# A change to a kernel

A Trainium2 kernel in raw Bass. Each change is traced through the code before it is run; then its result is given, and at the end why.

## The inputs

From the reference program:

~~~python
kernel_name = 'mk_xattn_seq_d4_seqx_r8_2d4f05'
~~~

The reference program's inputs, by name, type and shape:

~~~text
x: float32 [8, 256, 128]
ctx_768: float32 [8, 64, 96]
L0_xattn_wq1: float32 [128, 1024]
L0_xattn_wk1: float32 [128, 1024]
L0_xattn_wv1: float32 [128, 1024]
L0_xattn_wo1: float32 [1024, 128]
L0_xattn_bo1: float32 [128]
L0_xattn_wq2: float32 [128, 1024]
L0_xattn_wk2: float32 [96, 1024]
L0_xattn_wv2: float32 [96, 1024]
L0_xattn_wo2: float32 [1024, 128]
L0_xattn_bo2: float32 [128]
L0_xattn_w_ff1: float32 [128, 1024]
L0_xattn_b_ff1: float32 [1024]
L0_xattn_w_ff2: float32 [512, 128]
L0_xattn_b_ff2: float32 [128]
L0_xattn_g1: float32 [128]
L0_xattn_b1: float32 [128]
L0_xattn_g2: float32 [128]
L0_xattn_b2: float32 [128]
L0_xattn_g3: float32 [128]
L0_xattn_b3: float32 [128]
L1_xattn_Wq: float32 [128, 128]
L1_xattn_Wk: float32 [128, 96]
L1_xattn_Wv: float32 [128, 96]
L1_xattn_Wo: float32 [128, 128]
L1_xattn_bo: float32 [128]
L2_xattn_pre_w1: float32 [96, 128]
L2_xattn_pre_w2: float32 [128, 128]
L2_xattn_norm_w: float32 [4, 128]
L2_xattn_in_proj_w: float32 [4, 512, 128]
L2_xattn_conv_w: float32 [4, 256, 4]
L2_xattn_conv_b: float32 [4, 256]
L2_xattn_x_proj_w: float32 [4, 40, 256]
L2_xattn_dt_proj_w: float32 [4, 256, 8]
L2_xattn_dt_proj_b: float32 [4, 256]
L2_xattn_A_log: float32 [4, 256, 16]
L2_xattn_D_param: float32 [4, 256]
L2_xattn_out_proj_w: float32 [4, 128, 256]
L2_xattn_final_norm_w: float32 [128]
L3_xattn_ln1_g: float32 [128]
L3_xattn_ln1_b: float32 [128]
L3_xattn_ln2_g: float32 [128]
L3_xattn_ln2_b: float32 [128]
L3_xattn_ln3_g: float32 [128]
L3_xattn_ln3_b: float32 [128]
L3_xattn_Wq1: float32 [128, 1024]
L3_xattn_Wk1: float32 [128, 1024]
L3_xattn_Wv1: float32 [128, 1024]
L3_xattn_Wo1: float32 [1024, 128]
L3_xattn_bo1: float32 [128]
L3_xattn_Wq2: float32 [128, 1024]
L3_xattn_Wk2: float32 [96, 1024]
L3_xattn_Wv2: float32 [96, 1024]
L3_xattn_Wo2: float32 [1024, 128]
L3_xattn_bo2: float32 [128]
L3_xattn_Wff1: float32 [128, 1024]
L3_xattn_bff1: float32 [1024]
L3_xattn_Wff2: float32 [512, 128]
L3_xattn_bff2: float32 [128]
~~~

## The kernel

This version passes the check below. Parts that the changes do not touch are left out, as marked.

~~~python
from contextlib import ExitStack
import concourse.bass as bass
from concourse import mybir
F32 = mybir.dt.float32
F32R = mybir.dt.float32r
ALU = mybir.AluOpType
ACT = mybir.ActivationFunctionType
AX = mybir.AxisListType
P = 128
BATCH, TOKENS, DIM = 8, 256, 128
CTX, CTX_DIM = 64, 96
SEQ = CTX + TOKENS
HEADS = 16
PAIRS = HEADS // 2
FF = 512
STATES, DT_RANK, CONV = 16, 8, 4
INNER = 2
# ... lines 18 to 24 stand in the diff
W_DT, W_X_COLS = 192, 448
V_ALOG, V_CONVB, V_D, V_NORM, V_COLS = 0, 32, 34, 36, 37
DEEP = 4
SPLIT = 6
def program(nc, ins, out):
    ctx = ExitStack()
    with ctx:
        def sb(name, shape, dt=F32):
            return ctx.enter_context(nc.sbuf_tensor(name, shape, dt))
        def sem(name):
            return ctx.enter_context(nc.semaphore(name))
        resid = sb("resid", [P, BATCH, SEQ])
        mean_w = sb("mean_w", [P, P])
        ident = sb("ident", [P, P])
        sel = sb("sel", [P, 32, P], F32R)
        ctxT = sb("ctxT", [CTX_DIM, BATCH * CTX])
        small = sb("small", [P, 64])
        wk1 = sb("wk1", [P, PAIRS, P])
        bq1 = sb("bq1", [P, PAIRS, 2 * P])
        wv1 = sb("wv1", [P, 2 * BANK])
        wo1 = sb("wo1", [P, PAIRS, P])
        wk2 = sb("wk2", [P, PAIRS, CTX_DIM])
        bq2 = sb("bq2", [P, PAIRS, 2 * P])
        wv2 = sb("wv2", [P, PAIRS, CTX_DIM])
        bo2 = sb("bo2", [P, PAIRS, 2 * P])
        wf1 = sb("wf1", [P, 2 * FF])
        wf2 = sb("wf2", [P, 4, P])
        pre1 = sb("pre1", [CTX_DIM, P])
        pre2 = sb("pre2", [P, P])
        conv_w = sb("conv_w", [P, CONV, 2 * P])
        w_z = sb("w_z", [P, 2 * P])
        w_x = sb("w_x", [P, W_X_COLS])
        w_o = sb("w_o", [P, 2 * P])
# ... lines 58 to 63 stand in the diff
        vo2 = sb("vo2", [CTX_DIM, HEADS, P])
        raw_w = m1[:].rearrange("p h c -> p (h c)")[:, 0:2 * P]
        raw_taps = m1[:].rearrange("p h c -> p (h c)")[:, 2 * P:2 * P + CONV * 2 * P].rearrange("p (k c) -> p k c", k=CONV)
        arena = sb("arena", [P, ARENA])
        class Arena:
            def __init__(self):
                self.at = 0
            def take(self, cols, parts=P):
                a = arena[0:parts, self.at:self.at + cols]
                self.at += cols
                assert self.at <= ARENA, self.at
                return a
        ps = ctx.enter_context(nc.psum_tensor("ps", [P, 8, BANK], F32))
# ... lines 77 to 79 left out
        const = phase("const", "pool mean ident sel self_zero")
        SELF = ("fold_full fold_free xb kq kq0 kq1 s_full max exp rinv scaled misc_full misc_free "
                "pt_full0 pt_full1 pt_free0 pt_free1 av ot fold_done")
        CROSS = ("foldm_full foldm_a foldm_d kx_full kx_a kx_d ctxb v_full v_free xb s_full max sub exp sum rinv scaled "
                 "pt_full0 pt_full1 pt_free0 pt_free1 y_full resid")
        FFN = "g_full g_free a_full gelu ff y_full resid"
        LN = "mean cent sq var lnv rstd xhat done"
        ph = {}
        def instances(name, signals, who):
            sems = phase(name, signals)
            for k, (n, folds) in enumerate(who):
                ph[n] = dict(first=(k == 0), seqs=BATCH * k, folds=folds, **sems)
        instances("self", SELF, [("self0", 0), ("self3", PAIRS)])
        instances("cross", CROSS, [("cross0", 0), ("cross1", 16), ("cross3", 24)])
        instances("ff", FFN, [("ff0", 0), ("ff3", 0)])
        ln = phase("ln", LN)
        for k, n in enumerate(("ln01", "ln02", "ln03", "ln31", "ln32", "ln33")):
# ... lines 97 to 103 stand in the diff
               "bo1": 18, "final": 19, "bf01": 20, "bf31": 28}
        def vec(name, n=1, at=0):
            c = VEC[name] + at
            return small[:, c:c + n]
        def tokens(b, n=1):
            if n == 1:
                return resid[:, bass.ds(b, 1), CTX:SEQ].rearrange("p a t -> p (a t)")
            return resid[:, b:b + n, CTX:SEQ]
        block = ctx.enter_context(nc.Block())
        def ln_buffers():
# ... lines 114 to 116 left out
            sq = a.take(4 * BANK).rearrange("p (c t) -> p c t", t=BANK)
            return xn, cent, sq
        def ln_tensor(pe, s, before):
            xn, cent, sq = ln_buffers()
            if before:
                pe.wait_ge(*before)
            for c in range(4):
                nc.tensor.matmul(ps[:, c, :], mean_w[:], tokens(2 * c, 2), start=True, stop=True).then_inc(s["mean"], 1)
            for c in range(4):
                pe.wait_ge(s["sq"], s["k"] + c + 1)
                nc.tensor.matmul(ps[:, 4 + c, :], mean_w[:], sq[:, c, :], start=True, stop=True).then_inc(s["var"], 1)
        def ln_scalar(act, s, before=None):
            xn, cent, sq = ln_buffers()
            for c in range(4):
                act.wait_ge(s["cent"], s["k"] + c + 1)
                nc.scalar.activation(sq[:, c, :], cent[:, c, :], ACT.Square).then_inc(s["sq"], 1)
            for c in range(4):
                act.wait_ge(s["var"], s["k"] + c + 1)
                nc.scalar.activation(ps[:, c, :], ps[:, 4 + c, :], ACT.Ln, bias=EPS).then_inc(s["lnv"], 1)
                act.wait_ge(s["lnv"], s["k"] + c + 1)
                nc.scalar.activation(ps[:, c, :], ps[:, c, :], ACT.Exp, scale=-0.5).then_inc(s["rstd"], 1)
        def ln_vector(dve, s, g, b):
            xn, cent, sq = ln_buffers()
            for c in range(4):
                dve.wait_ge(s["mean"], s["k"] + c + 1)
                nc.vector.tensor_tensor(cent[:, c, :].rearrange("p (a t) -> p a t", a=2), tokens(2 * c, 2),
                                        ps[:, c, :].rearrange("p (a t) -> p a t", a=2), ALU.subtract).then_inc(s["cent"], 1)
            for c in range(4):
                dve.wait_ge(s["rstd"], s["k"] + c + 1)
                nc.vector.scalar_tensor_tensor(cent[:, c, :], cent[:, c, :], vec(g), ps[:, c, :], ALU.mult, ALU.mult).then_inc(s["xhat"], 1)
                dve.wait_ge(s["xhat"], s["k"] + c + 1)
                nc.vector.tensor_scalar(xn[:, 2 * c:2 * c + 2, :].rearrange("p a t -> p (a t)"), cent[:, c, :], vec(b), None, ALU.add).then_inc(s["done"], 1)
# ... lines 149 to 162 left out
        def fold_copy(eng, copy, par, dst, groups, parts, full, freed, past, k, scale):
            pieces, n = fold_pieces(groups)
            dst = dst[:].rearrange("p h c -> p (h c)")
            for g, c in pieces:
                at = g * (HEADS // groups * P) + c
                if k % 2 == par:
                    eng.wait_ge(full, past + k + 1)
                    copy(dst[0:parts, at:at + n], ps[0:parts, k % 4, 0:n], scale).then_inc(freed[par], 1)
                k += 1
            return k
        def act_copy(o, i, scale=1.0):
            return nc.scalar.activation(o, i, ACT.Copy, scale=scale)
        def dve_copy(o, i, scale=1.0):
            return nc.vector.tensor_scalar(o, i, scale, None, ALU.mult) if scale != 1.0 else nc.vector.tensor_copy(o, i)
# ... lines 177 to 191 left out
        def self_tensor(pe, s, lnp, weights):
# ... lines 193 to 198 left out
            with pe.Fori(0, BATCH) as b:
                nb = b + s["seqs"]
                xb, kx, v, p, pt, ot = (B[n] for n in ("xb", "kx", "v", "p", "pt", "ot"))
                x_dyn = B["xn"][:, bass.ds(b, 1), :].rearrange("p a t -> p (a t)")
# ... lines 203 to 215 left out
                def scores(st):
# ... lines 217 to 219 left out
                    for i in range(2):
                        h = 4 * q + 2 * i
                        mm = nc.tensor.matmul(ps[:, 2 * t + i, :], xb[:, t * P:(t + 1) * P], kx[:, h:h + 2, :], start=True, stop=True)
                    mm.then_inc(s["s_full"], 1)
                def transposes(st):
                    q, t = divmod(st, 2)
                    pe.wait_ge(s["scaled"], nb * STEPS + (st + 1))
                    for f, (full, freed) in enumerate(((s["pt_full0"], s["pt_free0"]), (s["pt_full1"], s["pt_free1"]))):
                        pe.wait_ge(freed, nb * STEPS + (st + 1))
                        for i in range(2):
                            for j in range(2):
                                c = (2 * i + j) * P
                                mm = nc.tensor.transpose(ps[:, 4 + f, c:c + P], p[:, t, 2 * f + i, j * P:(j + 1) * P], ident[:])
                        mm.then_inc(full, 1)
                def head_outputs(q):
# ... lines 235 to 237 left out
                    for g in range(2):
                        for j in range(2):
                            for o in range(2):
                                h = 4 * q + 2 * g + o
                                mm = nc.tensor.matmul(ps[64 * o:64 * o + 64, 6, g * TOKENS:(g + 1) * TOKENS], v[:, j, h * 64:(h + 1) * 64],
# ... lines 243 to 245 left out
                for h in range(4):
                    mm = keys(h, ps[:, h // 2, (h % 2) * TOKENS:(h % 2 + 1) * TOKENS])
                mm.then_inc(s["kq"], 1)
                pe.wait_ge(s["exp"], nb * STEPS + STEPS)
                for h in range(4):
                    mm = keys(4 + h, ps[:, 2 + h // 2, (h % 2) * TOKENS:(h % 2 + 1) * TOKENS])
# ... lines 252 to 276 left out
                for g in range(PAIRS):
                    mm = nc.tensor.matmul(ps[:, 7, 0:TOKENS], wo1[:, g, :], ot[:, g, :], start=(g == 0), stop=(g == PAIRS - 1))
                mm.then_inc(s["misc_full"], 1)
        def self_scalar(act, s, lnp):
# ... lines 281 to 284 left out
            with act.Fori(0, BATCH) as b:
# ... lines 286 to 289 left out
                def exps(st):
                    q, t = divmod(st, 2)
                    act.wait_ge(s["max"], nb * STEPS + (st + 1))
                    for i in range(4):
                        e = nc.scalar.activation(p[:, t, i, :], ps[:, 2 * t + i // 2, (i % 2) * TOKENS:(i % 2 + 1) * TOKENS], ACT.Exp,
                                                 bias=B["max"][:, t, i:i + 1], accum_out=B["sum"][:, t, i:i + 1])
# ... lines 296 to 397 left out
        def cross_tensor(pe, s, groups, before, weights):
# ... lines 399 to 412 left out
            with pe.Fori(0, BATCH) as b:
                nb = b + s["seqs"]
                xb, kx, v, p, pt, ctxb = (B[n] for n in ("xb", "kx", "v", "p", "pt", "ctxb"))
                def values(k):
                    pe.wait_ge(s["v_free"], nb * 2 + (k + 1))
                    for o in range(2):
                        mm = nc.tensor.matmul(ps[64 * o:64 * o + 64, 7, :], ctxb, vo[:, 4 * k:4 * k + 4, o, :], start=True, stop=True, skip_group_check=True)
                    mm.then_inc(s["v_full"], 1)
                def scores(t):
                    pe.wait_ge(s["sub"], nb * 2 + (t + 1))
                    for i in range(2):
                        mm = nc.tensor.matmul(ps[:, 2 * t + i, :], xb[:, t * P:(t + 1) * P], kx[:, 8 * i:8 * i + 8, bass.ds(b * CTX, CTX)], start=True, stop=True)
                    mm.then_inc(s["s_full"], 1)
                def transposes(t):
                    pe.wait_ge(s["scaled"], nb * 2 + (t + 1))
                    for f, (full, freed) in enumerate(((s["pt_full0"], s["pt_free0"]), (s["pt_full1"], s["pt_free1"]))):
                        pe.wait_ge(freed, nb * 2 + (t + 1))
                        for i in range(4):
                            g = 4 * f + i
                            mm = nc.tensor.transpose(ps[:, 4 + f, i * P:(i + 1) * P], p[:, t, 2 * g:2 * g + 2, :].rearrange("p h j -> p (h j)"), ident[:])
# ... lines 433 to 445 left out
                for g in range(PAIRS):
                    mm = nc.tensor.matmul(ps[:, 6, 0:TOKENS], v[:, g, :], pt[:, g, :], start=(g == 0), stop=(g == PAIRS - 1))
                mm.then_inc(s["y_full"], 1)
        def cross_scalar(act, s, groups, scale):
            B = cross_buffers()
            k = fold_copy(act, act_copy, 0, m2, groups, CTX_DIM, s["foldm_full"], (s["foldm_a"], s["foldm_d"]), s["folds"], 0, scale)
            fold_copy(act, act_copy, 0, vo2, groups, CTX_DIM, s["foldm_full"], (s["foldm_a"], s["foldm_d"]), s["folds"], k, 1.0)
            for h in range(0, HEADS, 2):
                act.wait_ge(s["kx_full"], 2 * s["seqs"] + h + 1)
                act_copy(B["kx"][:, h, :], ps[:, h % 4, :]).then_inc(s["kx_a"], 1)
            with act.Fori(0, BATCH) as b:
                nb = b + s["seqs"]
                p, pt = B["p"], B["pt"]
                def exps(t):
                    act.wait_ge(s["sub"], nb * 2 + (t + 3))
                    e = p[:, t, :, :].rearrange("p h j -> p (h j)")
                    nc.scalar.activation(e, e, ACT.Exp).then_inc(s["exp"], 1)
                def turn(t):
                    act.wait_ge(s["pt_full1"], nb * 2 + (t + 1))
                    act_copy(pt[:, 4:8, t * P:(t + 1) * P], ps[:, 5, :].rearrange("p (g t) -> p g t", g=4)).then_inc(s["pt_free1"], 1)
                exps(0)
                act.wait_ge(s["v_full"], nb * 2 + 1)
                act_copy(B["v"][:, 0:4, :].rearrange("p g c -> p (g c)"), ps[:, 7, :]).then_inc(s["v_free"], 1)
                exps(1)
                act.wait_ge(s["v_full"], nb * 2 + 2)
                act_copy(B["v"][:, 4:8, :].rearrange("p g c -> p (g c)"), ps[:, 7, :]).then_inc(s["v_free"], 1)
                turn(0)
                turn(1)
        def cross_vector(dve, s, groups, scale, bias):
            B = cross_buffers()
            k = fold_copy(dve, dve_copy, 1, m2, groups, CTX_DIM, s["foldm_full"], (s["foldm_a"], s["foldm_d"]), s["folds"], 0, scale)
            fold_copy(dve, dve_copy, 1, vo2, groups, CTX_DIM, s["foldm_full"], (s["foldm_a"], s["foldm_d"]), s["folds"], k, 1.0)
            for h in range(1, HEADS, 2):
                dve.wait_ge(s["kx_full"], 2 * s["seqs"] + h + 1)
                dve_copy(B["kx"][:, h, :], ps[:, h % 4, :]).then_inc(s["kx_d"], 1)
            for c, n in ((s["v_free"], 1), (s["sub"], 2), (s["pt_free0"], 1), (s["pt_free1"], 1), (s["resid"], 1)) if s["first"] else ():
                dve.sem_inc(c, n)
            with dve.Fori(0, BATCH) as b:
# ... lines 484 to 486 left out
                def shift(t):
# ... lines 488 to 491 left out
                    nc.vector.tensor_tensor(p[:, t, :, :], sc, mx[:, t, :].unsqueeze(2).to_broadcast([P, HEADS, CTX]), ALU.subtract).then_inc(s["sub"], 1)
                def inverse(t):
                    dve.wait_ge(s["exp"], nb * 2 + (t + 1))
                    nc.vector.tensor_reduce(sm[:, t, :], p[:, t, :, :], AX.X, ALU.add).then_inc(s["sum"], 1)
                    dve.wait_ge(s["sum"], nb * 2 + (t + 1))
                    nc.vector.reciprocal(ri[:, t, :], sm[:, t, :]).then_inc(s["rinv"], 1)
                def turn(t):
                    dve.wait_ge(s["pt_full0"], nb * 2 + (t + 1))
                    dve_copy(pt[:, 0:4, t * P:(t + 1) * P], ps[:, 4, :].rearrange("p (g t) -> p g t", g=4)).then_inc(s["pt_free0"], 1)
# ... lines 501 to 507 left out
                nc.vector.scalar_tensor_tensor(tokens(b), ps[:, 6, 0:TOKENS], vec(bias), tokens(b), ALU.add, ALU.add).then_inc(s["resid"], 1)
        def xn_source(b):
            return cross_buffers()["xn"][:, bass.ds(b, 1), :].rearrange("p a t -> p (a t)")
        def cross_pool(pool, s, source, ready):
# ... lines 512 to 515 left out
            with pool.Fori(0, BATCH) as b:
                nb = b + s["seqs"]
                nc.gpsimd.tensor_copy(xb, source(b)).then_inc(s["xb"], 1)
                nc.gpsimd.tensor_copy(ctxb, ctxT[:, bass.ds(b * CTX, CTX)]).then_inc(s["ctxb"], 1)
                for t in range(2):
                    pool.wait_ge(s["rinv"], nb * 2 + (t + 1))
                    nc.gpsimd.tensor_tensor(p[:, t, :, :], p[:, t, :, :], B["rinv"][:, t, :].unsqueeze(2).to_broadcast([P, HEADS, CTX]),
                                            ALU.mult).then_inc(s["scaled"], 1)
# ... lines 524 to 530 left out
        def ff_tensor(pe, s, lnp, weights):
# ... lines 532 to 534 left out
            with pe.Fori(0, BATCH) as b:
                nb = b + s["seqs"]
                x_dyn = xn[:, bass.ds(b, 1), :].rearrange("p a t -> p (a t)")
# ... lines 538 to 544 left out
                pe.wait_ge(s["resid"], nb + 1)
                for m in range(4):
                    pe.wait_ge(s["ff"], nb * 4 + (m + 5))
                    mm = nc.tensor.matmul(ps[:, 6, 0:TOKENS], wf2[:, m, :], prod[:, m, :], start=(m == 0), stop=(m == 3))
                mm.then_inc(s["y_full"], 1)
        def ff_scalar(act, s, lnp, bias):
            xn, gel, prod = ff_buffers()
            act.wait_ge(*lnp["ready"])
            if s["first"]:
                act.sem_inc(s["gelu"], 4)
            with act.Fori(0, BATCH) as b:
                nb = b + s["seqs"]
                for m in range(4):
                    act.wait_ge(s["g_full"], nb * 4 + (m + 1))
                    act.wait_ge(s["ff"], nb * 4 + (m + 1))
                    nc.scalar.activation(gel[:, m, :], ps[:, m, 0:TOKENS], ACT.Gelu, bias=vec(bias, 1, 4 + m)).then_inc(s["gelu"], 1)
        def ff_vector(dve, s, bias, out_bias):
            xn, gel, prod = ff_buffers()
            if s["first"]:
                dve.sem_inc(s["ff"], 4)
            if s["first"]:
                dve.sem_inc(s["resid"], 1)
            with dve.Fori(0, BATCH) as b:
                nb = b + s["seqs"]
                for m in range(4):
                    dve.wait_ge(s["gelu"], nb * 4 + (m + 5))
                    dve.wait_ge(s["a_full"], nb * 4 + (2 * (m // 2) + 2))
                    nc.vector.scalar_tensor_tensor(prod[:, m, :], ps[:, 4 + m // 2, (m % 2) * TOKENS:(m % 2 + 1) * TOKENS], vec(bias, 1, m), gel[:, m, :],
                                                   ALU.add, ALU.mult).then_inc(s["ff"], 1)
                dve.wait_ge(s["y_full"], nb + 1)
                nc.vector.scalar_tensor_tensor(tokens(b), ps[:, 6, 0:TOKENS], vec(out_bias), tokens(b), ALU.add, ALU.add).then_inc(s["resid"], 1)
        def mamba_buffers():
            a = Arena()
# ... lines 578 to 584 stand in the diff
            for n in ("da", "h", "hc"):
                two(n, DEEP)
            B["csb"] = a.take(DEEP * SEQ).rearrange("p (s t) -> p s t", s=DEEP)
            for n in ("sq", "rs", "x96"):
                B[n] = a.take(SEQ)
            B["hn"] = a.take(CONV - 1 + SEQ)
            B["pe"] = whole(B["h"], 0)[:, 0:BATCH * CTX]
            B["pl"] = whole(B["h"], 1)[:, 0:BATCH * CTX]
            return B
        def whole(t, k=0):
            return t[:, k, :, :].rearrange("p i t -> p (i t)")
# ... lines 596 to 605 stand in the diff
            return resid[:, bass.ds(b, 1), :].rearrange("p a t -> p (a t)")
        def mamba_loop(eng, front, states, new_layer=None):
            for n in range(STATES):
                front(n, 0, 0, 0)
            states(0, SPLIT, 0, 0, 0, None, (1, 0, 1))
            def turn(l, b, last):
                k = b if isinstance(b, int) else 0
                g = l * BATCH + b
                def unit(j):
                    if isinstance(b, int) and k + j >= BATCH:
# ... lines 616 to 618 left out
            def run(l, b, par, last):
                g, one, two = turn(l, b, last)
                if new_layer is not None and one is not None and isinstance(b, int) and b == BATCH - 2 and not last:
                    new_layer(l + 1)
                states(SPLIT, STATES, g, l, par, None, one)
# ... lines 624 to 634 left out
                layer(l, False)
            layer(LAYERS - 1, True)
        def mamba_tensor(pe):
            B = mamba_buffers()
            pe.wait_ge(ld["pre"], 32)
            pe.wait_ge(*PREV)
            nc.tensor.matmul(ps[:, 6, :], pre1[:], ctxT[:], start=True, stop=True).then_inc(s["pre_full"], 1)
            pe.wait_ge(s["pre_t"], 1)
            nc.tensor.matmul(ps[:, 7, :], pre2[:], B["pe"], start=True, stop=True).then_inc(s["pre_full"], 1)
# ... lines 644 to 682 stand in the diff
            def reduce(n, g):
                if n == 0:
                    pe.wait_ge(s["y0"], g * 2 + 2)
                pe.wait_ge(s["hc"], g * STATES + (n + DEEP + 1))
                for i in range(2):
                    mm = nc.tensor.matmul(ps_y[:, i, :], ident[:], B["hc"][:, n % DEEP, i, :], start=(n == 0), stop=(n == STATES - 1), skip_group_check=True)
                mm.then_inc(s["yfull"], 1)
            def back(n, g, l, more):
                if n < 2:
                    reduce(STATES - 2 + n, g)
                if n == 4:
                    pe.wait_ge(s["w_o"], l * 16 + 16)
                    pe.wait_ge(s["yg"], g + 1)
                    if more:
                        pe.wait_ge(s["cev"], (g + 1) * STATES + (n + 2))
                    for i in range(2):
                        mm = nc.tensor.matmul(ps_c, w_o[:, i * P:(i + 1) * P], B["y"][:, 0, i, :], start=(i == 0), stop=(i == 1))
                    mm.then_inc(s["o_full"], 1)
                if n == 5 and more:
                    pe.wait_ge(s["resid"], g + (BATCH + 1))
            def states(lo, hi, g, l, p, before, ahead):
                for n in range(lo, hi):
                    if g is not None:
# ... lines 706 to 708 left out
                        if n + 1 < STATES:
# ... lines 710 to 712 left out
                    if g is not None:
                        if n >= 2:
                            reduce(n - 2, g)
                        for m in () if n == 4 and before is not None else (5, 6) if n == 5 and before is not None else (n + 1,) if n + 1 < STATES else ():
# ... lines 717 to 720 left out
        def mamba_scalar(act):
            B = mamba_buffers()
            act.wait_ge(s["pre_full"], 1)
            nc.scalar.activation(B["pe"], ps[:, 6, :], ACT.Exp, scale=-1.0).then_inc(s["pre_e"], 1)
            act.wait_ge(ld["mvec"], 16)
            nc.scalar.activation(nega[:], mvec[:].rearrange("p (l c) -> p l c", c=V_COLS)[:, :, V_ALOG:V_ALOG + 2 * STATES], ACT.Exp).then_inc(s["nega0"], 1)
            act.wait_ge(s["pre_l"], 1)
            nc.scalar.activation(B["pl"], B["pe"], ACT.Ln).then_inc(s["pre_s"], 1)
            act.wait_ge(s["pre_s"], 1)
            nc.scalar.activation(B["pl"], B["pl"], ACT.Exp, scale=-1.0).then_inc(s["pre_s"], 1)
            act.wait_ge(s["nega"], 1)
            def front(n, g, l, p):
# ... lines 733 to 779 stand in the diff
                    if ahead is not None:
                        front(n, ahead[0], ahead[1], (p + 1) % 2)
            mamba_loop(act, front, states)
        def mamba_vector(dve):
            B = mamba_buffers()
            dve.wait_ge(s["pre_e"], 1)
            nc.vector.tensor_scalar(B["pe"], B["pe"], 1e19, 1.0, ALU.min, ALU.add).then_inc(s["pre_l"], 1)
            dve.wait_ge(s["nega0"], 1)
            nc.vector.tensor_scalar(nega[:], nega[:], -1.0, None, ALU.mult).then_inc(s["nega"], 1)
            dve.wait_ge(s["pre_s"], 2)
            nc.vector.tensor_tensor(B["pe"], ps[:, 6, :], B["pl"], ALU.mult).then_inc(s["pre_t"], 1)
            dve.wait_ge(s["pre_full"], 2)
            nc.vector.memset(B["hn"][:, 0:CONV - 1], 0.0).then_inc(s["pre_done"], 1)
            nc.vector.memset(B["x96"][96:P, :], 1.0).then_inc(s["pre_done"], 1)
# ... lines 794 to 839 stand in the diff
                    for i in range(2):
                        nc.vector.scalar_tensor_tensor(B["y"][:, 0, i, :], B["xi"][:, p, i, :], layer_vector(l, V_D + i), ps_y[:, i, :], ALU.mult, ALU.add)\
                            .then_inc(s["y0"], 1)
                if n == 5:
                    dve.wait_ge(s["o_full"], g + 1)
                    nc.vector.tensor_tensor(slot_of(slot), slot_of(slot), ps_c, ALU.add).then_inc(s["resid"], 1)
            def states(lo, hi, g, l, p, before, ahead):
                for n in range(lo, hi):
                    if before is not None:
                        back(n, before[0], before[1], (p + 1) % 2, before[2])
                    if g is not None:
                        if n == 0:
# ... lines 852 to 860 stand in the diff
                    if ahead is not None:
                        front(n, ahead[0], ahead[1], (p + 1) % 2, ahead[2])
            mamba_loop(dve, lambda n, g, l, p: front(n, g, l, p, 0), states)
        def mamba_pool(pool):
# ... lines 865 to 872 stand in the diff
            def front(n, g, l, p, slot):
# ... lines 874 to 888 stand in the diff
            def back(n, g, p):
                if n == 3:
                    pool.wait_ge(s["y0"], g * 2 + 4)
                    pool.wait_ge(s["zs"], g + 1)
                    nc.gpsimd.tensor_tensor(whole(B["y"]), whole(B["y"]), whole(B["zs"], p), ALU.mult).then_inc(s["yg"], 1)
            def states(lo, hi, g, l, p, before, ahead):
                for n in range(lo, hi):
                    if before is not None:
                        back(n, before[0], (p + 1) % 2)
                    if g is not None:
                        pool.wait_ge(s["h"], g * STATES + (n + DEEP + 1))
                        pool.wait_ge(s["cev"], g * STATES + (n + 2))
                        pool.wait_ge(s["yfull"], g * STATES + (n + 1))
                        nc.gpsimd.tensor_tensor(B["hc"][:, n % DEEP], B["h"][:, n % DEEP], B["csb"][:, n % DEEP:n % DEEP + 1, :].to_broadcast([P, 2, SEQ]),
# ... lines 903 to 909 stand in the diff
        def final_tensor(pe):
            sq = arena[:, 0:4 * BANK].rearrange("p (c t) -> p c t", t=BANK)
            for c in range(4):
                pe.wait_ge(fin["sq"], c + 1)
                nc.tensor.matmul(ps[:, c, :], mean_w[:], sq[:, c, :], start=True, stop=True).then_inc(fin["ms"], 1)
        def final_scalar(act):
            sq = arena[:, 0:4 * BANK].rearrange("p (c t) -> p c t", t=BANK)
            act.wait_ge(*DONE)
            for c in range(4):
                nc.scalar.activation(sq[:, c, :].rearrange("p (a t) -> p a t", a=2), tokens(2 * c, 2), ACT.Square).then_inc(fin["sq"], 1)
            for c in range(4):
                act.wait_ge(fin["ms"], c + 1)
                nc.scalar.activation(ps[:, 4 + c, :], ps[:, c, :], ACT.Ln, bias=EPS).then_inc(fin["lnv"], 1)
                act.wait_ge(fin["lnv"], c + 1)
                nc.scalar.activation(ps[:, 4 + c, :], ps[:, 4 + c, :], ACT.Exp, scale=-0.5).then_inc(fin["rs"], 1)
        def final_vector(dve):
            for c in range(4):
                dve.wait_ge(fin["rs"], c + 1)
                nc.vector.scalar_tensor_tensor(tokens(2 * c, 2), tokens(2 * c, 2), vec("final"), ps[:, 4 + c, :].rearrange("p (a t) -> p a t", a=2),
                                               ALU.mult, ALU.mult).then_inc(fin["xn"], 1)
# ... lines 930 to 933 left out
        def resid_done(s):
            return s["resid"], s["seqs"] + BATCH + 1
        @block.sync
        def _(sp):
            sp.dma_start(resid[:, :, CTX:SEQ], ins["x"]).then_inc(ld["x"], 16)
            sp.dma_start(small[:, 0:36], ins["vectors"]).then_inc(ld["small"], 16)
            for dst, n in ((wk1, "wk1_0"), (bq1, "bq1_0"), (wv1, "wv1_0"), (wo1, "wo1_0")):
                sp.dma_start(dst[:], ins[n]).then_inc(ld["self0"], 16)
            sp.dma_start(ctxT[:], ins["ctx"]).then_inc(ld["cross0"], 16)
            for dst, n in ((wk2, "wk2_0"), (bq2, "bq2_0"), (wv2, "wv2_0"), (bo2, "bo2_0")):
                sp.dma_start(dst[:], ins[n]).then_inc(ld["cross0"], 16)
            for dst, n in ((wf1, "wf1_0"), (wf2, "wf2_0")):
                sp.dma_start(dst[:], ins[n]).then_inc(ld["ff0"], 16)
            for dst, n in ((pre1, "pre1"), (pre2, "pre2")):
                sp.dma_start(dst[:], ins[n]).then_inc(ld["pre"], 16)
            sp.wait_ge(*self_done(self0))
            for dst, n in ((wk1, "wk1_3"), (bq1, "bq1_3"), (wv1, "wv1_3"), (wo1, "wo1_3")):
                sp.dma_start(dst[:], ins[n]).then_inc(ld["self3"], 16)
            sp.wait_ge(cross0["foldm_full"], 2 * PAIRS)
            for dst, n in ((wk2, "wk2_1"), (wv2, "wv2_1")):
                sp.dma_start(dst[:].rearrange("p g c -> p (g c)")[:, 0:CTX_DIM], ins[n]).then_inc(ld["cross1"], 16)
            for dst, n in ((bq2, "bq2_1"), (bo2, "bo2_1")):
                sp.dma_start(dst[:], ins[n]).then_inc(ld["cross1"], 16)
            sp.wait_ge(*resid_done(ff0))
            for dst, n in ((wf1, "wf1_3"), (wf2, "wf2_3")):
                sp.dma_start(dst[:], ins[n]).then_inc(ld["ff3"], 16)
            sp.wait_ge(cross1["foldm_full"], 24)
            for dst, n in ((wk2, "wk2_3"), (bq2, "bq2_3"), (wv2, "wv2_3"), (bo2, "bo2_3")):
                sp.dma_start(dst[:], ins[n]).then_inc(ld["cross3"], 16)
            sp.dma_start(mvec[:], ins["mvec"]).then_inc(ld["mvec"], 16)
            def raw_weights(l):
                sp.dma_start(raw_w, ins["mraw"][bass.ds(l, 1), :, :].rearrange("a p c -> p (a c)")).then_inc(mb["raw"], 16)
                sp.dma_start(raw_taps.rearrange("p k c -> p (k c)"), ins["mtaps"][bass.ds(l, 1), :].rearrange("a c -> (a c)").partition_broadcast(P)).then_inc(mb["raw"], 16)
            def layer_weights(dst, n, l, signal):
                sp.dma_start(dst[:], ins[n][bass.ds(l, 1), :, :].rearrange("a p c -> p (a c)")).then_inc(signal, 16)
            raw_weights(0)
            layer_weights(w_z, "mz", 0, mb["w_z"])
            layer_weights(w_x, "mx", 0, mb["w_x"])
            layer_weights(w_o, "mo", 0, mb["w_o"])
            with sp.Fori(1, LAYERS) as l:
                sp.wait_ge(mb["fold"], l)
# ... lines 975 to 981 stand in the diff
            with sp.Fori(0, BATCH) as b:
                sp.wait_ge(ff3["resid"], b + (BATCH + 2))
                sp.dma_start(out[:, bass.ds(b, 1), :], resid[:, bass.ds(b, 1), CTX:SEQ]).then_inc(ld["out"], 16)
            sp.wait_ge(ld["out"], BATCH * 16)
        @block.gpsimd
        def _(pool):
            nc.gpsimd.memset(mean_w[:], 1.0 / DIM).then_inc(const["mean"], 1)
            nc.gpsimd.memset(ident[:], 0.0).then_inc(const["pool"], 1)
            pool.wait_ge(const["pool"], 1)
# ... lines 991 to 1024 left out
        def _(dve):
# ... lines 1026 to 1028 left out
            dve_copy(sel[:], arena[:, SEL_AT:SEL_AT + 32 * P].rearrange("p (n c) -> p n c", c=P)).then_inc(const["sel"], 1)
# ... lines 1030 to 1045 left out
        def _(pe):
# ... lines 1047 to 1055 left out
            pe.wait_ge(const["sel"], 1)
# ... lines 1057 to 1144 left out
~~~

## The check

Each version is built for the chip and then run in the instruction-level simulator with its race detector on. The run must end, and the outputs must be finite and agree with the reference within bounds. A version can fail by a data race, a semaphore race, a deadlock, NaN or inf, wrong values, a read of memory that it has not written, or a refusal by the build. The simulator fills memory that was never written with NaN and refuses most reads of bytes that still belong to an earlier tile.

## Change 1, to the kernel above

~~~diff
--- before.py
+++ after.py
@@ -18,7 +18,7 @@
 LAYERS = 4
 EPS = 1e-5
 BANK = 512
-ARENA = 19203
+ARENA = 19203 + 640
 SEL_AT = 12288
 QUADS = HEADS // 4
 STEPS = 2 * QUADS
@@ -58,6 +58,7 @@
         mvec = sb("mvec", [P, LAYERS * V_COLS])
         nega = sb("nega", [P, LAYERS * 2 * STATES])
         nega_cur = sb("nega_cur", [P, 2, 2 * STATES])
+        conv_b = sb("conv_b", [P, 2, 2])
         x2 = sb("x2", [P, 2, SEQ], F32R)
         m1 = sb("m1", [P, HEADS, P])
         m2 = sb("m2", [CTX_DIM, HEADS, P])
@@ -97,7 +98,7 @@
             ph[n] = dict(k=4 * k, ready=(ln["done"], 4 * k + 4), **ln)
         mb = phase("mamba", "pre_full pre_e pre_l pre_s pre_t pre_done raw w_z w_x w_o fold nega0 nega "
                             "sq ms lnv rs hn conv cv xe xc xl xs xi z_full z ze zc zl zg zs xd_full x96 hi x2 "
-                            "zdt_full a_cur abs e l c q s1 s2 s3 dt u bfull cfull da cev dbu h hc yfull y0 yg o_full resid")
+                            "zdt_full a_cur b_cur abs relu er e l c q s1 s2 dt u bfull cfull da cev dbu h hc yfull y0 yg o_full resid")
         fin = phase("fin", "sq ms lnv rs xn")
         VEC = {"g01": 0, "b01": 1, "g02": 2, "b02": 3, "g03": 4, "b03": 5, "bo01": 6, "bo02": 7, "bf02": 8,
                "g31": 9, "b31": 10, "g32": 11, "b32": 12, "g33": 13, "b33": 14, "bo31": 15, "bo32": 16, "bf32": 17,
@@ -578,7 +579,7 @@
             B = {}
             def two(name, sets=1):
                 B[name] = a.take(sets * 2 * SEQ).rearrange("p (s i t) -> p s i t", s=sets, i=2)
-            for n in ("ex", "ez", "cv", "c", "a", "y"):
+            for n in ("ex", "ez", "cv", "c", "a", "r", "y"):
                 two(n)
             for n in ("xi", "zs", "dt", "u"):
                 two(n, 2)
@@ -596,10 +597,10 @@
         s = mb
         PREV = (ph["cross1"]["resid"], 2 * BATCH + 1)
         ps_dbu = ps[:, 0:2, :].rearrange("p k c -> p (k c)")[:, 0:2 * SEQ]
-        ps_b = ps[:, 2, 0:SEQ]
+        ps_b = (ps[:, 2, 0:SEQ], ps[:, 7, 0:SEQ])
         ps_c = ps[:, 3, 0:SEQ]
         ps_y = ps[:, 4:6, 0:SEQ]
-        ps_front = ps[:, 6:8, 0:SEQ]
+        ps_front = ps[:, 6, 0:SEQ]
         def layer_vector(l, c, n=1):
             return mvec[:, bass.ds(l * V_COLS + c, n)]
         def slot_of(b):
@@ -644,39 +645,45 @@
             def front(n, g, l, p):
                 if n == 0:
                     pe.wait_ge(s["sq"], g + 1)
-                    nc.tensor.matmul(ps_front[:, 0, :], mean_w[:], B["sq"], start=True, stop=True).then_inc(s["ms"], 1)
+                    nc.tensor.matmul(ps_front, mean_w[:], B["sq"], start=True, stop=True).then_inc(s["ms"], 1)
                 if 2 <= n < 6:
                     i, k = divmod(2 * (n - 2), CONV)
                     if n == 2:
                         pe.wait_ge(s["hn"], g + 1)
                         pe.wait_ge(s["fold"], l + 1)
+                    if n == 4:
+                        pe.wait_ge(s["cv"], g * 2 + 1)
                     for k in (k, k + 1):
-                        mm = nc.tensor.matmul(ps_front[:, i, :], conv_w[:, k, i * P:(i + 1) * P], B["hn"][:, k:k + SEQ], start=(k == 0), stop=(k == CONV - 1))
+                        mm = nc.tensor.matmul(ps_front, conv_w[:, k, i * P:(i + 1) * P], B["hn"][:, k:k + SEQ], start=(k == 0), stop=(k == CONV - 1))
                     if k == CONV - 1:
                         mm.then_inc(s["conv"], 1)
                 if n in (6, 7):
                     i = n - 6
                     if i == 0:
                         pe.wait_ge(s["w_z"], l * 16 + 16)
-                    pe.wait_ge(s["cv"], g * 2 + i + 1)
-                    nc.tensor.matmul(ps_front[:, i, :], w_z[:, i * P:(i + 1) * P], B["hn"][:, CONV - 1:], start=True, stop=True).then_inc(s["z_full"], 1)
-                if n == 9:
+                        pe.wait_ge(s["cv"], g * 2 + 2)
+                    else:
+                        pe.wait_ge(s["z"], g * 2 + 1)
+                    nc.tensor.matmul(ps_front, w_z[:, i * P:(i + 1) * P], B["hn"][:, CONV - 1:], start=True, stop=True).then_inc(s["z_full"], 1)
+                if n == 8:
                     pe.wait_ge(s["w_x"], l * 16 + 16)
-                    pe.wait_ge(s["z"], g + 1)
+                    pe.wait_ge(s["z"], g * 2 + 2)
                     pe.wait_ge(s["xi"], g + 1)
                     for i in range(2):
-                        mm = nc.tensor.matmul(ps_front[0:96, 0, :], w_x[:, 96 * i:96 * (i + 1)], B["xi"][:, p, i, :], start=(i == 0), stop=(i == 1))
+                        mm = nc.tensor.matmul(ps_front[0:96, :], w_x[:, 96 * i:96 * (i + 1)], B["xi"][:, p, i, :], start=(i == 0), stop=(i == 1))
                     mm.then_inc(s["xd_full"], 1)
-                if n == 10:
-                    pe.wait_ge(s["x96"], g + 1)
-                    for i in range(2):
-                        mm = nc.tensor.matmul(ps_front[:, i, :], w_x[:, W_DT + i * P:W_DT + (i + 1) * P], B["x96"], start=True, stop=True)
-                    mm.then_inc(s["zdt_full"], 1)
+                if n in (9, 10):
+                    i = n - 9
+                    if i == 0:
+                        pe.wait_ge(s["x96"], g + 1)
+                    else:
+                        pe.wait_ge(s["relu"], g * 2 + 1)
+                    nc.tensor.matmul(ps_front, w_x[:, W_DT + i * P:W_DT + (i + 1) * P], B["x96"], start=True, stop=True).then_inc(s["zdt_full"], 1)
             def broadcast_b(n, g, p):
                 if n == 0:
                     pe.wait_ge(s["x2"], g + 1)
                 pe.wait_ge(s["dbu"], g * STATES + (n + 1))
-                nc.tensor.matmul(ps_b, sel[0:96, n, :], x2[0:96, p, :], start=True, stop=True).then_inc(s["bfull"], 1)
+                nc.tensor.matmul(ps_b[n % 2], sel[0:96, n, :], x2[0:96, p, :], start=True, stop=True).then_inc(s["bfull"], 1)
             def broadcast_c(n, g, p):
                 pe.wait_ge(s["cev"], g * STATES + (n + 1))
                 nc.tensor.matmul(ps_c, sel[0:96, STATES + n, :], x2[0:96, p, :], start=True, stop=True).then_inc(s["cfull"], 1)
@@ -733,47 +740,61 @@
                 ex, ez, a = (whole(B[x]) for x in ("ex", "ez", "a"))
                 if n == 1:
                     act.wait_ge(s["ms"], g + 1)
-                    nc.scalar.activation(B["rs"], ps_front[:, 0, :], ACT.Ln, bias=EPS).then_inc(s["lnv"], 1)
+                    nc.scalar.activation(B["rs"], ps_front, ACT.Ln, bias=EPS).then_inc(s["lnv"], 1)
                     act.wait_ge(s["lnv"], g + 1)
                     nc.scalar.activation(B["rs"], B["rs"], ACT.Exp, scale=-0.5).then_inc(s["rs"], 1)
-                if n == 6:
+                if n in (3, 5):
+                    i = (n - 3) // 2
+                    act.wait_ge(s["b_cur"], g + 1)
+                    act.wait_ge(s["conv"], g * 2 + (i + 1))
+                    nc.scalar.activation(B["cv"][:, 0, i, :], ps_front, ACT.Identity, bias=conv_b[:, p, i:i + 1]).then_inc(s["cv"], 1)
+                if n == 5:
                     act.wait_ge(s["cv"], g * 2 + 2)
                     nc.scalar.activation(ex, whole(B["cv"]), ACT.Exp, scale=-1.0).then_inc(s["xe"], 1)
-                if n == 7:
+                if n == 6:
                     act.wait_ge(s["xc"], g + 1)
                     nc.scalar.activation(ex, ex, ACT.Ln).then_inc(s["xl"], 1)
                     act.wait_ge(s["xl"], g + 1)
                     nc.scalar.activation(ex, ex, ACT.Exp, scale=-1.0).then_inc(s["xs"], 1)
-                if n == 9:
-                    act.wait_ge(s["z"], g + 1)
+                if n in (6, 7):
+                    i = n - 6
+                    act.wait_ge(s["z_full"], g * 2 + (i + 1))
+                    act_copy(B["zs"][:, p, i, :], ps_front).then_inc(s["z"], 1)
+                if n == 8:
+                    act.wait_ge(s["z"], g * 2 + 2)
                     nc.scalar.activation(ez, whole(B["zs"], p), ACT.Exp, scale=-1.0).then_inc(s["ze"], 1)
                     act.wait_ge(s["xd_full"], g + 1)
-                    act_copy(B["x96"][0:96, :], ps_front[0:96, 0, :]).then_inc(s["x96"], 1)
+                    act_copy(B["x96"][0:96, :], ps_front[0:96, :]).then_inc(s["x96"], 1)
+                if n in (9, 10):
+                    i = n - 9
+                    act.wait_ge(s["zdt_full"], g * 2 + (i + 1))
+                    nc.scalar.activation(B["a"][:, 0, i, :], ps_front, ACT.Abs).then_inc(s["abs"], 1)
+                    nc.scalar.activation(B["r"][:, 0, i, :], ps_front, ACT.Relu).then_inc(s["relu"], 1)
+                if n == 11:
+                    act.wait_ge(s["abs"], g * 2 + 2)
+                    nc.scalar.activation(ex, a, ACT.Exp, scale=-1.0).then_inc(s["e"], 1)
+                    act.wait_ge(s["e"], g + 1)
+                    nc.scalar.activation(a, ex, ACT.Ln, bias=1.0).then_inc(s["l"], 1)
+                    nc.scalar.activation(whole(B["cv"]), ex, ACT.Square, scale=0.5 ** 0.5).then_inc(s["q"], 1)
                 if n == 13:
                     act.wait_ge(s["zc"], g + 1)
                     nc.scalar.activation(ez, ez, ACT.Ln).then_inc(s["zl"], 1)
                 if n == 14:
                     act.wait_ge(s["zl"], g + 1)
                     nc.scalar.activation(ez, ez, ACT.Exp, scale=-1.0).then_inc(s["zg"], 1)
-                if n == 11:
-                    act.wait_ge(s["zdt_full"], g + 1)
-                    nc.scalar.activation(B["a"][:, 0], ps_front, ACT.Abs).then_inc(s["abs"], 1)
-                    act.wait_ge(s["abs"], g + 1)
-                    nc.scalar.activation(ex, a, ACT.Exp, scale=-1.0).then_inc(s["e"], 1)
-                if n == 12:
-                    act.wait_ge(s["e"], g + 1)
-                    nc.scalar.activation(a, ex, ACT.Ln, bias=1.0).then_inc(s["l"], 1)
+            def decay(n, g, p):
+                if n == 0:
+                    act.wait_ge(s["a_cur"], g + 1)
+                    act.wait_ge(s["dt"], g + 1)
+                act.wait_ge(s["h"], g * STATES + (n + 1))
+                for i in range(2):
+                    e = nc.scalar.activation(B["da"][:, n % DEEP, i, 1:SEQ], B["dt"][:, p, i, 1:SEQ], ACT.Exp, scale=nega_cur[:, p, i * STATES + n:i * STATES + n + 1])
+                e.then_inc(s["da"], 1)
             def states(lo, hi, g, l, p, before, ahead):
                 for n in range(lo, hi):
                     if g is not None:
-                        if n == 0:
-                            act.wait_ge(s["a_cur"], g + 1)
-                            act.wait_ge(s["dt"], g + 1)
-                        act.wait_ge(s["h"], g * STATES + (n + 1))
-                        for i in range(2):
-                            e = nc.scalar.activation(B["da"][:, n % DEEP, i, 1:SEQ], B["dt"][:, p, i, 1:SEQ], ACT.Exp,
-                                                     scale=nega_cur[:, p, i * STATES + n:i * STATES + n + 1])
-                        e.then_inc(s["da"], 1)
+                        for m in (0, 1) if n == 0 else (n + 1,) if n + 1 < STATES else ():
+                            decay(m, g, p)
                         act.wait_ge(s["cfull"], g * STATES + (n + 1))
                         act.wait_ge(s["hc"], g * STATES + (n + 1))
                         act_copy(B["csb"][:, n % DEEP, :], ps_c).then_inc(s["cev"], 1)
@@ -794,46 +815,45 @@
             nc.vector.memset(B["da"][:, :, :, 0:1], 0.0).then_inc(s["pre_done"], 1)
             dve_copy(resid[:, :, 0:CTX], ps[:, 7, :].rearrange("p (b j) -> p b j", j=CTX)).then_inc(s["pre_done"], 1)
             dve.wait_ge(s["pre_done"], 4)
-            for c, n in ((s["resid"], BATCH), (s["dbu"], 1), (s["h"], DEEP), (s["y0"], 2)):
+            for c, n in ((s["resid"], BATCH), (s["dbu"], 2), (s["h"], DEEP), (s["y0"], 2)):
                 dve.sem_inc(c, n)
             def front(n, g, l, p, slot):
                 ex, ez, a, c, cv = (whole(B[x]) for x in ("ex", "ez", "a", "c", "cv"))
                 if n == 1:
                     dve.wait_ge(s["rs"], g + 1)
                     nc.vector.scalar_tensor_tensor(B["hn"][:, CONV - 1:], slot_of(slot), layer_vector(l, V_NORM), B["rs"], ALU.mult, ALU.mult).then_inc(s["hn"], 1)
-                if n in (4, 6):
-                    i = (n - 4) // 2
-                    dve.wait_ge(s["conv"], g * 2 + (i + 1))
-                    nc.vector.tensor_scalar(B["cv"][:, 0, i, :], ps_front[:, i, :], layer_vector(l, V_CONVB + i), None, ALU.add).then_inc(s["cv"], 1)
-                if n == 7:
+                    dve_copy(conv_b[:, p, :], layer_vector(l, V_CONVB, 2)).then_inc(s["b_cur"], 1)
+                if n == 6:
                     dve.wait_ge(s["xe"], g + 1)
                     nc.vector.tensor_scalar(ex, ex, 1e19, 1.0, ALU.min, ALU.add).then_inc(s["xc"], 1)
-                if n == 8:
-                    dve.wait_ge(s["z_full"], g * 2 + 2)
-                    dve_copy(B["zs"][:, p], ps_front).then_inc(s["z"], 1)
-                if n == 10:
+                if n == 7:
+                    dve.wait_ge(s["xs"], g + 1)
+                    nc.vector.tensor_tensor(whole(B["xi"], p), cv, ex, ALU.mult).then_inc(s["xi"], 1)
+                if n == 9:
                     dve.wait_ge(s["x96"], g + 1)
                     dve_copy(x2[0:96, p, :], B["x96"][0:96, :]).then_inc(s["hi"], 1)
                     dve.wait_ge(s["hi"], g + 1)
                     nc.vector.tensor_tensor(x2[32:64, p, :], B["x96"][32:64, :], x2[32:64, p, :], ALU.subtract).then_inc(s["x2"], 1)
-                if n == 11:
+                if n == 10:
                     dve.wait_ge(s["ze"], g + 1)
                     nc.vector.tensor_scalar(ez, ez, 1e19, 1.0, ALU.min, ALU.add).then_inc(s["zc"], 1)
                 if n == 12:
+                    dve_copy(nega_cur[:, p, :], nega[:, bass.ds(l * 2 * STATES, 2 * STATES)]).then_inc(s["a_cur"], 1)
                     dve.wait_ge(s["e"], g + 1)
                     nc.vector.tensor_scalar(c, ex, 1.0, -1.0, ALU.add, ALU.add).then_inc(s["c"], 1)
-                    nc.vector.scalar_tensor_tensor(cv, ex, -0.5, ex, ALU.mult, ALU.mult).then_inc(s["q"], 1)
-                if n == 13:
                     dve.wait_ge(s["l"], g + 1)
                     dve.wait_ge(s["c"], g + 1)
-                    nc.vector.tensor_tensor(c, a, c, ALU.subtract).then_inc(s["s1"], 1)
+                    nc.vector.tensor_tensor(c, c, a, ALU.subtract).then_inc(s["s1"], 1)
+                if n == 13:
                     dve.wait_ge(s["q"], g + 1)
                     dve.wait_ge(s["s1"], g + 1)
-                    nc.vector.scalar_tensor_tensor(c, c, 0.0, cv, ALU.min, ALU.max).then_inc(s["s2"], 1)
-                    dve_copy(nega_cur[:, p, :], nega[:, bass.ds(l * 2 * STATES, 2 * STATES)]).then_inc(s["a_cur"], 1)
+                    nc.vector.scalar_tensor_tensor(c, c, 0.0, cv, ALU.max, ALU.min).then_inc(s["s2"], 1)
+                    dve.wait_ge(s["er"], g + 1)
+                    dve.wait_ge(s["s2"], g + 1)
+                    nc.vector.tensor_tensor(whole(B["dt"], p), whole(B["r"]), c, ALU.subtract).then_inc(s["dt"], 1)
                 if n == 14:
-                    dve.wait_ge(s["s3"], g + 1)
-                    nc.vector.scalar_tensor_tensor(B["dt"][:, p], ps_front, 0.0, B["c"][:, 0], ALU.max, ALU.add).then_inc(s["dt"], 1)
+                    dve.wait_ge(s["dt"], g + 1)
+                    nc.vector.tensor_tensor(whole(B["u"], p), whole(B["dt"], p), whole(B["xi"], p), ALU.mult).then_inc(s["u"], 1)
             def back(n, g, l, p, slot):
                 if n == 3:
                     dve.wait_ge(s["yfull"], g * STATES + (STATES + DEEP))
@@ -852,9 +872,9 @@
                             dve.wait_ge(s["u"], g + 1)
                         dve.wait_ge(s["bfull"], g * STATES + (n + 1))
                         dve.wait_ge(s["h"], g * STATES + (n + DEEP))
-                        nc.vector.tensor_tensor(ps_dbu.rearrange("p (i t) -> p i t", i=2), B["u"][:, p], ps_b.unsqueeze(1).to_broadcast([P, 2, SEQ]),
+                        nc.vector.tensor_tensor(ps_dbu.rearrange("p (i t) -> p i t", i=2), B["u"][:, p], ps_b[n % 2].unsqueeze(1).to_broadcast([P, 2, SEQ]),
                                                 ALU.mult).then_inc(s["dbu"], 1)
-                        dve.wait_ge(s["dbu"], g * STATES + (n + 2))
+                        dve.wait_ge(s["dbu"], g * STATES + (n + 3))
                         dve.wait_ge(s["da"], g * STATES + (n + 1))
                         dve.wait_ge(s["hc"], g * STATES + (n + 1))
                         nc.vector.tensor_tensor_scan(whole(B["h"], n % DEEP), whole(B["da"], n % DEEP), ps_dbu, 0.0, ALU.mult, ALU.add).then_inc(s["h"], 1)
@@ -865,8 +885,8 @@
             B = mamba_buffers()
             for c, n in ((s["hc"], DEEP), (s["yfull"], DEEP), (s["cev"], 1)):
                 pool.sem_inc(c, n)
-            def fold(l):
-                if not isinstance(l, int):
+            def fold(l, first=False):
+                if not first:
                     pool.wait_ge(s["conv"], l * 2 * BATCH)
                 pool.wait_ge(s["raw"], l * 32 + 32)
                 nc.gpsimd.tensor_tensor(conv_w[:], raw_taps, raw_w.unsqueeze(1).to_broadcast([P, CONV, 2 * P]), ALU.mult).then_inc(s["fold"], 1)
@@ -874,15 +894,10 @@
                 if n == 0:
                     pool.wait_ge(s["resid"], g + 1)
                     nc.gpsimd.tensor_tensor(B["sq"], slot_of(slot), slot_of(slot), ALU.mult).then_inc(s["sq"], 1)
-                if n == 8:
-                    pool.wait_ge(s["xs"], g + 1)
-                    nc.gpsimd.tensor_tensor(whole(B["xi"], p), whole(B["cv"]), whole(B["ex"]), ALU.mult).then_inc(s["xi"], 1)
-                if n == 13:
-                    pool.wait_ge(s["s2"], g + 1)
-                    nc.gpsimd.tensor_tensor(whole(B["c"]), whole(B["c"]), whole(B["ex"]), ALU.add).then_inc(s["s3"], 1)
-                if n == 14:
-                    pool.wait_ge(s["dt"], g + 1)
-                    nc.gpsimd.tensor_tensor(whole(B["u"], p), whole(B["dt"], p), whole(B["xi"], p), ALU.mult).then_inc(s["u"], 1)
+                if n == 11:
+                    pool.wait_ge(s["relu"], g * 2 + 2)
+                    pool.wait_ge(s["e"], g + 1)
+                    nc.gpsimd.tensor_tensor(whole(B["r"]), whole(B["r"]), whole(B["ex"]), ALU.add).then_inc(s["er"], 1)
                 if n == 15:
                     pool.wait_ge(s["zg"], g + 1)
                     nc.gpsimd.tensor_tensor(whole(B["zs"], p), whole(B["zs"], p), whole(B["ez"]), ALU.mult).then_inc(s["zs"], 1)
@@ -903,7 +918,7 @@
                                                 ALU.mult).then_inc(s["hc"], 1)
                     if ahead is not None:
                         front(n, ahead[0], ahead[1], (p + 1) % 2, ahead[2])
-            fold(0)
+            fold(0, first=True)
             pool.wait_ge(s["pre_done"], 4)
             mamba_loop(pool, lambda n, g, l, p: front(n, g, l, p, 0), states, fold)
         DONE = (mb["resid"], (LAYERS + 1) * BATCH)
@@ -975,7 +990,7 @@
                 raw_weights(l)
                 sp.wait_ge(mb["z_full"], l * 2 * BATCH)
                 layer_weights(w_z, "mz", l, mb["w_z"])
-                sp.wait_ge(mb["zdt_full"], l * BATCH)
+                sp.wait_ge(mb["zdt_full"], l * 2 * BATCH)
                 layer_weights(w_x, "mx", l, mb["w_x"])
                 sp.wait_ge(mb["o_full"], l * BATCH)
                 layer_weights(w_o, "mo", l, mb["w_o"])
~~~

### Trace

1. Hunks in order.
- `ARENA` grows by 640 columns.
- `conv_b` [128,2,2] is a new tensor.
- Semaphores `b_cur relu er` are added and `s3` goes.
- `mamba_buffers` gains `r`.
- `ps_b` becomes banks 2 and 7; `ps_front` becomes bank 6 alone.
- PE front: single-bank hand-offs, `z` and `zdt_full` now two per turn.
- ACT takes the conv bias, z copy, relu and square; decay runs one state ahead.
- DVE: `dbu` seed 2; it takes `xi` and `u`, with new softplus arithmetic and `ps_b[n % 2]`.
- Pool: `fold(first)`, loses `xi`, `s3` and `u`, gains `er`.
- Sync: the `zdt_full` threshold doubles.

2. Arena sum. Seven singles make 4480 columns, four doubles 5120, `da h hc` 7680, `csb` 1280, `sq rs x96` 960, `hn` 323. That totals 19843 = 19203+640, so the assert holds exactly. The growth is 2560+16 bytes. The printed tensors add to 195948 bytes per partition against roughly 212992 usable (Trainium skill, SBUF page), so space closes. Semaphores rise by two to roughly 145.

3. Does bank 7 still hold setup data when the first odd `ps_b` lands? `pre2` writes bank 7 and DVE copies it to `resid` with `pre_done`. DVE waits `pre_done` 4 before `sem_inc(dbu, 2)`, and `broadcast_b(1)` at g=0 waits `dbu >= 2`. Ordered.

4. `dbu` counts. After state n the value is 2+16g+n+1. `broadcast_b(n)` waits 16g+n+1, so state n-2 is done, the last reader of that bank. For g=1, n=0 it waits 17: state 14 of g=0, bank 2; n=1 waits 18: state 15, bank 7. DVE waits 16g+n+3 before the scan, exactly its own product. PE writing bank 7 while DVE reads bank 2 is no collision.

5. Bank 6 in one turn, g=0.
- `ms` is read by the Ln, and conv 0 starts after `hn`, which follows `rs` and `lnv`.
- Conv 0 signals at n=3, ACT Identity makes `cv`=1, and PE n=4 waits 1.
- Conv 1 signals at n=5, `cv`=2, and PE n=6 waits 2.
- z0 is copied (`z`=1) and PE n=7 waits 1; z1 gives `z`=2 and PE n=8 waits 2.
- `xd` is copied (`x96`), and PE n=9 waits it.
- zdt0 is read by Abs then Relu, and PE n=10 waits `relu` 1.

Does that last wait cover Abs? The skill states ACT is strict FIFO, and Abs is ahead of Relu; `da` likewise signals only on the second of two activations. Strict FIFO concerns the queue, so the completion claim rests more weakly. For i=1 the next `ms` has a firmer chain in step 6.

6. Does `ms` for g+1 overwrite zdt1 of g too soon? PE no longer waits for state 0's product at `broadcast_b(1)`, which used to imply `dt`. PE n=0 still waits `sq`. Pool issues `sq` only after `wait_ge(s["h"], g * STATES + (n + DEEP + 1))` at n=0, meaning scan 0 of g is done, hence `u`, `dt`, `er`, `relu` 2g+2 and `e` (which waited both `abs`). Closed, and on every turn.

7. Reused SBUF.
- `ex`: exp(-a) at n=11 overwrites the sigmoid DVE reads for `xi`; ACT waited `xd_full` at n=8, and PE waited `xi`. Next turn's `xe` at n=5 follows decay(0)'s wait on `dt`, which followed `er`.
- `cv`: the Square at n=11 has the same `xi` cover; the next Identity at n=3 follows `dt`, after `s2` read `cv`.
- `a`: Ln overwrites it after `e`; the next Abs follows `dt`.
- `r`: Relu writes, Pool waits `relu` 2g+2 and `e`, DVE waits `er`.
- `zs[p]`: ACT now writes at n=6. Pool's `yg` read of the same half happens in back(3); PE waits `yg` at back(4), before its `z_full` of n=6, which ACT waits. Closed.
- `conv_b[p]`: last read two turns earlier, and `b_cur` guards the new read.
- `nega_cur[p]` at n=12 and `dt[p]` at n=13 replace values of two turns back; DVE has waited all `da` of that turn.

8. DVE reads of its own results: `xi` by `u` at n=14. DVE waited `x96` at n=9, which came after `xd_full` and so after `xi`. `s1` waits `c`; `s2` waits `s1`; `dt` waits `s2`; `u` waits `dt`; the product waits `u`. `xi` over the old `xi` read by `y0` at n=3 is separated by the `h` waits of states 4 to 7.

9. `x2` writing moves to n=9. DVE's `hc >= 16g+10` with seed 4 proves six products of turn g, so the previous turn's broadcasts are finished. The odd half's `broadcast_b` reads of g-1 are followed by their products on DVE. Closed.

10. Decay lookahead. At n=0 it runs 0 and 1, at n=5 it runs 6, the second call starts at n=6 with 7, and n=14 gives 15. Each state occurs once and `da` reaches 16 per turn. decay(m) waits `h >= 16g+m+1`, so scan m-4 has released the slot. Could it block `csb(n)` in a cycle? decay(n+1) needs scan n-3, whose B broadcast PE issued earlier. No cycle on the printed lines. The exact PE placement in 706 to 720 is left out.

11. Front deadlocks. In the warm-up, ACT n=6 needs `xc` from DVE n=6, which needs `xe` from ACT n=5. DVE n=7 needs `xs`, PE n=8 needs `xi` and `z` 2, ACT n=8 needs `xd_full`, PE n=9 needs `x96`. PE n=10 needs ACT n=9; Pool n=11 needs ACT n=11; DVE n=13 needs Pool n=11. In steady state `csb(n)` stands before ACT front(n), and the own wait of PE's C broadcast for n+1 needs only `csb(n)`. At the n=4/5 delay, C(5) needs cev of 4 and DVE back(5), neither needing ACT front(5). It progresses.

12. Arithmetic. Formerly c = clamp(l-((1+e)-1)) between -e²/2 and 0, plus e, plus max(z,0). Now c = min(max(((1+e)-1)-l,0), e²/2), and `dt = relu + e - c`. Square with scale 0.5**0.5 gives e²/2. Signs agree.

13. Layer turnover. At g=8l+6 the fold for l+1 waits `conv >= 16(l+1)`; turn 8l+7 ran conv through n=5 in the previous states(0,6). Reached. `first=True` only skips the zero fold. Sync's `zdt_full >= 16l` equals eight turns of two. `z_full` was already two per turn.

14. Operand legality. Pool touches only SBUF in `er`. ACT writes SBUF fp32 from PSUM with a [P,1] SBUF bias. DVE product reads one PSUM tensor. Each semaphore still has one incrementing engine after the moves (`cv`, `z`, `q` on ACT; `xi`, `u` on DVE).

15. Weighing. No fault was met. The riskiest new access is the reuse of bank 6 by `ms` of the next turn, closed by Pool's `h` wait ahead of `sq`. Residual risk is the Abs/Relu pair under one signal and the left-out PE lines. The forecast is a pass.

Verdict before the run: it passes the check (chance of passing: 88 in 100).

### Result

The version passed the check.

## Why change 1 passed

A near version failed with a data race:

~~~text
RaceCondition: Single-core race (core 0)
READ(conv_b) without proper synchronization with prior op WRITE(conv_b) which is DVE instruction #566, but this READ is only synchronized with DVE instructions through #565.
Prior Instruction I-3947 : DVE TensorCopy out=[dt.float32@conv_b_set:[[4, 128], [1, 2]]] in=[dt.float32@mvec_set+32:[[148, 128], [1, 2]]]  update:S[mamba_b_cur]++1
Current Instruction I-1771 : ACT Activation wait:S[mamba_conv]>=1 out=[dt.float32@arena_set+1280:[[19843, 128], [1, 320]]] in=[dt.float32@ps_set+3072:[[4096, 128], [1, 320]], dt.float32@conv_b_set:[[4, 128], [1, 1]], 1, 0] func=ActivationFunctionType.Identity  update:S[mamba_cv]++1
~~~

From that version to this one:

~~~diff
--- before.py
+++ after.py
@@ -746,4 +746,5 @@
                 if n in (3, 5):
                     i = (n - 3) // 2
+                    act.wait_ge(s["b_cur"], g + 1)
                     act.wait_ge(s["conv"], g * 2 + (i + 1))
                     nc.scalar.activation(B["cv"][:, 0, i, :], ps_front, ACT.Identity, bias=conv_b[:, p, i:i + 1]).then_inc(s["cv"], 1)
~~~

The place most easily broken is the new read of `conv_b`. Before the change DVE added `layer_vector(l, V_CONVB + i)` itself. Now DVE copies the bias with `dve_copy(conv_b[:, p, :], ...)` and ACT reads it in the Identity activation.

The copy is issued after the op that signals `hn`. In the warm-up turn PE's conv waits at its start for `hn` and Pool's `fold`, not `b_cur`, so ACT's wait on `conv` there reaches back to the `hn` write and not to the copy behind it. The near version lacked `act.wait_ge(s["b_cur"], g + 1)`. Its message names the pair: DVE #566, the TensorCopy that updates `mamba_b_cur`, against an ACT Activation with `wait:S[mamba_conv]>=1`, "only synchronized with DVE instructions through #565". By the code's order #565 is likely the `hn` op.

In this version turn g makes `b_cur` g+1 and ACT waits g+1 before the read, so the copy is complete. The rewrite of the same half two turns later is held too: before it DVE has waited `xe`, which ACT issues only after `cv` reached g*2+2, so both bias reads are over.

The deciding rule comes from the message: a wait covers a producer only up to the instruction whose increment it follows. The PSUM skill page agrees that an engine-attached update fires on completion of its own instruction. Behaviour on a chip: not run.

The trace in hindsight. Step 7 closed the decisive risk: "`b_cur` guards the new read". It did not say why `conv` alone falls short, nor which wait holds the later rewrite of the half.

Step 14 is false: "Each semaphore still has one incrementing engine". Pool seeds `yfull` (DEEP) and `cev` (1) through `pool.sem_inc(c, n)`, while PE and ACT increment them in the loop. The five names cited there do have a single engine. Step 13 is also inexact: `first=True` skips only the wait on `conv`, and the fold of layer 0 still runs.

Steps 10 and 11 rested partly on PE's left-out `states` lines, and step 2's semaphore total was an estimate. The pass settles in the simulator that the build fits, that the loop ends, and that the Abs/Relu pair under `relu` is accepted; it does not settle the chip.

To carry over. When a computation moves to another engine and its operand is first copied into a new buffer, check that the reader's waits reach the copy itself, for example through that copy's own semaphore or the increment of a later compute instruction of the same engine; a chain starting at the instruction just before the copy does not cover it.
